# A change to a kernel

A Trainium2 kernel in raw Bass. Each change is traced through the code before it is run; then its result is given, and at the end why.

## The inputs

The reference program's inputs, by name, type and shape:

~~~text
L0_attn_a_x: float32 [4, 512, 128]
L0_attn_a_W: float32 [400, 128]
L0_attn_b_Wi: float32 [128, 128]
L0_attn_b_Wf: float32 [128, 128]
L0_attn_b_Wg: float32 [128, 128]
L0_attn_b_conv_i: float32 [128, 4]
L0_attn_b_conv_f: float32 [128, 4]
L0_attn_b_g_norm_weight: float32 [128]
L0_attn_b_Wo: float32 [128, 128]
L0_ffn_gate_w: float32 [8, 128]
L0_ffn_expert_bias: float32 [8]
L0_ffn_w1: float32 [8, 128, 352]
L0_ffn_w2: float32 [8, 352, 128]
L0_ffn_w3: float32 [8, 128, 352]
~~~

## The kernel

This version passes the check below. Parts that the changes do not touch are left out, as marked.

~~~python
from contextlib import ExitStack
import concourse.bass as bass
from concourse import mybir
F32 = mybir.dt.float32
BF16 = mybir.dt.bfloat16
I32 = mybir.dt.int32
U32 = mybir.dt.uint32
ALU = mybir.AluOpType
ACT = mybir.ActivationFunctionType
AX = mybir.AxisListType
ADD, SUB, MUL = ALU.add, ALU.subtract, ALU.mult
P = 128
B, T, C = 4, 512, 128
NT = B * T // P
TB = T // P
H, HS = 16, 8
VW = HS + 1
GH = 4
NG = H // GH
GROUPS = B * NG
NE, HID = 8, 352
HC = [(0, 128), (128, 128), (256, 96)]
HP = P * len(HC)
TOPK = 2
HT = NT // 2
JOBS = 24
LN_EPS = 1e-5
LOG_EPS = 1e-7
CONV_K = 4
NEG = -1e30
OFF = [(i, j) for i in range(1, TB) for j in range(i)]
PAIR = {ij: n for n, ij in enumerate(OFF + [(j, j) for j in range(TB)])}
NOFF = len(OFF)
UNITS = 10
def unit_plan():
    plan = []
    for r in range(0, GH, 2):
        plan += [("diag", r), ("far", r), ("diag", r + 1), ("far", r + 1), ("mid", r)]
    return plan
PLAN = unit_plan()
def block_at(r, i, j):
    if i == j:
        return PLAN.index(("diag", r)), P * j
    if j == 1:
        return PLAN.index(("mid", r - r % 2)), 256 * (r % 2) + P * (i - 2)
    u = PLAN.index(("far", r))
    return (u, P * (i - 1)) if j == 0 else (u, 384)
def build(nc, x, W, Wi, Wf, Wg, conv_i, conv_f, gnw, Wo, gate_w, ebias, w1, w2, w3, out):
    x_rows = x.rearrange("b (t p) c -> p (b t) c", p=P)
    out_rows = out.rearrange("b (t p) c -> p (b t) c", p=P)
    xr = [nc.dram_tensor(f"routed_rows{hf}", [JOBS * P, C], F32, kind="Internal").ap() for hf in range(2)]
    parts_d = nc.dram_tensor("parts", [2, 2, H, 5, HS, T], BF16, kind="Internal").ap()
    gates_d = nc.dram_tensor("gates", [2, 2, H, 3, T], BF16, kind="Internal").ap()
    yr = [nc.dram_tensor(f"routed_out{hf}", [JOBS * P, C], F32, kind="Internal").ap() for hf in range(2)]
    with ExitStack() as ctx:
        def sb(name, shape, dt=F32):
            return ctx.enter_context(nc.sbuf_tensor(name, shape, dt))
        def sem(name):
            return ctx.enter_context(nc.semaphore(name))
        ps = ctx.enter_context(nc.psum_tensor("ps", [P, 8, 512], F32))
# ... lines 61 to 74 left out
        WT = sb("WT", [P, 3 * C + H])
# ... lines 76 to 97 left out
        s_xTp = sem("s_xTp")
        s_xT = sem("s_xT")
        s_out = sem("s_out")
        count = {"dve": 0, "act": 0, "pool": 0}
        def link(ins, sems={"dve": s_dve, "act": s_act, "pool": s_pool}, engs={"dve": nc.vector, "act": nc.scalar, "pool": nc.gpsimd}, who="dve"):
            count[who] += 1
            ins.then_inc(sems[who], 1)
            engs[who].wait_ge(sems[who], count[who])
        def bc(ap, shape):
            return ap.to_broadcast(shape)
        def norm_stats(n, hf):
            v = nc.vector
            t = range(HT * hf, HT * hf + HT)
            for i in t:
                ins = v.bn_stats(st6[:, i, :], xt[:, i, :])
            link(ins)
            for i in t:
                ins = v.bn_aggr(mv[:, i, :], st6[:, i, :])
            ins.then_inc(s_var, 1)
        def norm_root(n, hf):
            g = nc.gpsimd
            t = slice(HT * hf, HT * hf + HT)
            g.wait_ge(s_var, 2 * n + hf + 1)
            link(g.tensor_scalar(lnv[:, t], mv[:, t, 1], LN_EPS, None, ADD), who="pool")
            g.tensor_tensor(lnr[:, t], lnv[:, t], mhalf[:, :], ALU.pow).then_inc(s_std, 1)
        def norm_apply(n, hf):
            v = nc.vector
            if n:
                v.wait_ge(s_xTp, 4 * n - 2 + 2 * hf)
            v.wait_ge(s_std, 2 * n + hf + 1)
            for i in range(HT * hf, HT * hf + HT):
                v.tensor_scalar(xh[:, i, :], xt[:, i, :], mv[:, i, 0:1], lnr[:, i:i + 1], SUB, MUL).then_inc(s_norm, 1)
        def turn_tensor(n, c, bank):
            pe = nc.tensor
            pe.wait_ge(s_norm, NT * n + 4 * c + 4)
            for k in range(4):
                i = 4 * c + k
                ins = pe.transpose(ps[:, bank, P * k:P * k + P], xh[:, i, :], ident[:, :])
            ins.then_inc(s_xTp, 1)
        def turn_scalar(n, c, bank):
            a = nc.scalar
            a.wait_ge(s_xTp, 4 * n + c + 1)
            a.activation(xT[:, 512 * c:512 * c + 512], ps[:, bank, :], ACT.Copy).then_inc(s_xT, 1)
        L8 = sb("L8", [P, HT, NE])
        V8 = sb("V8", [P, HT, NE])
        Q8 = sb("Q8", [P, HT, NE])
        oh = sb("oh", [P, TOPK, HT, NE])
        m1 = sb("m1", [P, HT])
        m2 = sb("m2", [P, HT])
        wts = sb("wts", [P, TOPK, HT])
        chosen = sb("chosen", [P, HT, NE], BF16)
        totE = sb("totE", [P, NE, HT])
# ... lines 150 to 152 left out
        ends = sb("ends", [P, NE])
        first = sb("first", [P, NE])
        cmp16 = sb("cmp16", [P, NE, HT])
        cmpj = sb("cmpj", [P, JOBS, NE])
        slotf = sb("slotf", [P, TOPK, HT])
        slots = sb("slots", [P, 2, TOPK, HT], U32)
        jobf = sb("jobf", [P, JOBS])
        job_expert = sb("job_expert", [P, 2, JOBS], I32)
        room = sb("room", [P, (2 * B + B) * T])
        qk = room[:, 0:2 * B * T].rearrange("p (n b t) -> p n b t", n=2, b=B)
        GT = room[0:H, 2 * B * T:3 * B * T].rearrange("p (b t) -> p b t", b=B)
# ... lines 164 to 168 left out
        def asb(name, shape, dt=F32):
            return att.enter_context(nc.sbuf_tensor(name, shape, dt))
# ... lines 171 to 173 left out
        PP = asb("PP", [P, 2, UNITS, 512])
# ... lines 175 to 190 left out
        QS = asb("QS", [102, 2, 8, T], BF16)
        KS = asb("KS", [102, 2, 8, T], BF16)
        A = asb("A", [P, 4, 512])
        E = asb("E", [P, 4, 512])
        OT = asb("OT", [P, 7, P])
        tmp = asb("tmp", [P, 3, GH, VW])
        YS = asb("YS", [P, TB, H, VW])
        rn = asb("rn", [P, TB, H])
# ... lines 199 to 232 left out
        s_OT = sem("s_OT")
        s_Y = sem("s_Y")
        s_xa = sem("s_xa")
        BK_S, BK_D, BK_OFF, BK_DIA, BK_T = 0, 3, 5, 6, 7
        NCONST = 13
        PARTS, GPARTS = 9, 5
        STACKS = 16 * 8
        STORES = 16 * 10
        def proj_sync():
            sp = nc.sync
            for b in range(B):
                sp.dma_start(xt[:, TB * b:TB * b + TB, :], x_rows[:, TB * b:TB * b + TB, :]).then_inc(s_x, 16)
            sp.dma_start(Wrows[:, :, :], W[0:3 * C, :].rearrange("(n p) c -> p n c", p=P)).then_inc(s_w, 16)
            sp.dma_start(Wgr[:, :], W[3 * C:3 * C + H, :]).then_inc(s_w, 16)
            sp.dma_start(gwr[:, :], gate_w).then_inc(s_w, 16)
            sp.dma_start(ebt[:, :], ebias.partition_broadcast(P)).then_inc(s_eb, 16)
        def fill_sync():
            sp = nc.sync
            sp.wait_ge(s_const, 4)
            for t in (QS, KS):
                rows96 = t[72:96].rearrange("p s h t -> p (s h t)").bitcast(F32).rearrange("p (n c) -> p n c", c=C)
                sp.dma_start(rows96, bc(zeros[0:24, :].unsqueeze(1), [24, rows96.shape[1], C])).then_inc(s_fill, 16)
                gates = t[96:102].rearrange("p s h (n c) -> p (s h n) c", c=P)
                sp.dma_start(gates, bc(onesb[0:6, :].unsqueeze(1), [6, gates.shape[1], P])).then_inc(s_fill, 16)
        def clear_sync():
            sp = nc.sync
            sp.wait_ge(s_const, NCONST)
            for hf in range(2):
                sp.dma_start(xr[hf].rearrange("(p n) c -> p n c", p=P),
                             bc(zeros[:, :].unsqueeze(1), [P, JOBS, C])).then_inc(s_zero, 16)
        def stack_sync(n):
# ... lines 264 to 276 left out
            if n >= 2:
                sp.wait_ge(s_S, UNITS * 2 * (n - 1))
            heads = slice(8 * half, 8 * half + 8)
            for k in range(3):
# ... lines 281 to 290 left out
            def part1(t, v):
                link(g.memset(t[:], v), who="pool")
            def triangle(t, op, fill, base, pattern, cm):
                g.affine_select(out=t[:], in_=t[:], compare_op=op, fill=fill, base=base,
                                pattern=pattern, channel_multiplier=cm).then_inc(s_const, 1)
# ... lines 296 to 321 left out
        def bound_pool(hf):
            g = nc.gpsimd
            g.wait_ge(s_mx, 4 * (hf + 1))
            b2 = slice(2 * hf, 2 * hf + 2)
            g.partition_all_reduce(mxa[:, b2, :].rearrange("p b n -> p (b n)"), mx[:, b2, :].rearrange("p b n -> p (b n)"),
                                   P, bass.bass_isa.ReduceOp.max).then_inc(s_mxa, 1)
        def weights_tensor():
            pe = nc.tensor
            pe.wait_ge(s_const, 1)
            pe.wait_ge(s_w, 48)
            for n in range(3):
                pe.transpose(ps[:, 7, P * n:P * n + P], Wrows[:, n, :], ident[:, :])
            pe.transpose(ps[:, 7, 3 * P:3 * P + H], Wgr[:, :], ident[0:H, 0:H])
            pe.transpose(ps[:, 7, 3 * P + H:3 * P + H + NE], gwr[:, :], ident[0:NE, 0:NE]).then_inc(s_wT, 1)
# ... lines 336 to 392 left out
        def gates_scalar(hf):
            a = nc.scalar
            t = slice(HT * hf, HT * hf + HT)
            a.wait_ge(s_vz, 4 * (hf + 1))
            link(a.activation(az[:, t], z[:, t], ACT.Abs), who="act")
            link(a.activation(az[:, t], az[:, t], ACT.Exp, scale=-1.0), who="act")
            a.activation(az[:, t], az[:, t], ACT.Ln, bias=1.0).then_inc(s_l, 1)
        def decays_scalar(hf):
            a = nc.scalar
            b2 = slice(2 * hf, 2 * hf + 2)
            a.wait_ge(s_dif, hf + 1)
            a.activation(dec[:, b2], dec[:, b2], ACT.Exp).then_inc(s_exp, 1)
            a.activation(rowf[:, b2, 1:TB, :], rowf[:, b2, 1:TB, :], ACT.Exp).then_inc(s_exp, 1)
        def gates_vector(hf):
# ... lines 407 to 409 left out
            v.wait_ge(s_l, hf + 1)
            v.scalar_tensor_tensor(lg[:, t], z[:, t], 0.0, az[:, t], ALU.min, SUB).then_inc(s_lg, 1)
            v.wait_ge(s_gp, hf + 1)
            own, whole = (ps[:, 6, o:o + HT * H].rearrange("p (b t h) -> p b t h", b=2, t=TB) for o in (0, HT * H))
# ... lines 414 to 424 left out
        def gate_rows_vector(b):
            v = nc.vector
            v.wait_ge(s_gTp, b + 1)
            v.tensor_copy(GT[:, b, :], ps[0:H, 7, :]).then_inc(s_gT, 1)
        def bound_vector(hf):
            v = nc.vector
            for b in range(2 * hf, 2 * hf + 2):
                for n in range(2):
                    v.wait_ge(s_qk, 2 * b + n + 1)
                    v.tensor_reduce(mx[:, b, n:n + 1], qk[:, n, b, :], AX.X, ALU.max, apply_absolute_value=True).then_inc(s_mx, 1)
        def bound_scale_vector(hf):
            v = nc.vector
            b2 = slice(2 * hf, 2 * hf + 2)
            v.wait_ge(s_mxa, hf + 1)
            link(v.tensor_scalar(mxa[:, b2, :], mxa[:, b2, :], 1e-8, None, MUL))
            link(v.tensor_tensor(fs[:, b2], mxa[:, b2, 0], mxa[:, b2, 1], MUL))
            link(v.tensor_scalar(fs[:, b2], fs[:, b2], 1e-20, 1e30, ALU.max, ALU.min))
            link(v.reciprocal(fs[:, b2], fs[:, b2]))
            link(v.tensor_scalar(fs[:, b2], fs[:, b2], 1.25, 1.0, MUL, ALU.min))
            v.tensor_scalar(feps[:, b2], fs[:, b2], LOG_EPS, None, MUL).then_inc(s_fs, 1)
        def parts_vector(b, step):
# ... lines 446 to 462 left out
                for n in range(2):
                    v.tensor_copy(pt[:, n, 1, :], rest[:, n, :]).then_inc(s_part, 1)
            elif step == 4:
                v.wait_ge(s_part, done + 7)
                for n in range(2):
                    v.tensor_tensor(pt[:, n, 2, :], rest[:, n, :], pt[:, n, 1, :], SUB).then_inc(s_part, 1)
            elif step == 5:
                if b:
                    v.wait_ge(s_store, STORES * b)
                v.wait_ge(s_gT, b + 1)
                v.tensor_copy(gp[:, 0, 0, :], GT[:, b, :]).then_inc(s_gpart, 1)
            elif step == 6:
                v.wait_ge(s_gpart, gdone + 1)
                v.tensor_tensor(gr[:, :], GT[:, b, :], gp[:, 0, 0, :], SUB).then_inc(s_gpart, 1)
            elif step == 7:
                v.wait_ge(s_gpart, gdone + 2)
                v.tensor_copy(gp[:, 0, 1, :], gr[:, :]).then_inc(s_gpart, 1)
            elif step == 8:
                v.wait_ge(s_gpart, gdone + 3)
                v.tensor_tensor(gp[:, 0, 2, :], gr[:, :], gp[:, 0, 1, :], SUB).then_inc(s_gpart, 1)
            elif step == 9:
                v.wait_ge(s_gpart, gdone + 4)
                v.tensor_scalar(gp[:, 1, :, :], gp[:, 0, :, :], -1.0, None, MUL).then_inc(s_gpart, 1)
        def decayed_pool(b, n):
            g = nc.gpsimd
            if n == 0:
                g.wait_ge(s_exp, 2 * (b // 2) + 2)
                g.wait_ge(s_vz, 2 * b + 2)
                if b >= 2:
                    g.wait_ge(s_pv, UNITS * NG * (b - 1))
            j = (OFF + [(k, k) for k in range(TB)])[n][1]
            if n < NOFF:
                g.tensor_tensor(vp[:, b % 2, n, :, :], va[:, TB * b + j, :, :],
                                bc(dec[:, b, n, :].unsqueeze(2), [P, H, VW]), MUL).then_inc(s_vp, 1)
            else:
                g.tensor_copy(vp[:, b % 2, n, :, :], va[:, TB * b + j, :, :]).then_inc(s_vp, 1)
        LAG = 4
        LAST = UNITS * (GROUPS + 2) + LAG + 4
        def at(U, offset, stage, width=1):
            G, n = divmod(U - offset, UNITS)
            if 0 <= G < GROUPS and n < width:
                stage(G, n)
        def scores_tensor(G, u):
            pe = nc.tensor
            b, g = divmod(G, NG)
            n, half = 2 * b + g // 2, g % 2
            slot = n % 2
            kind, r = PLAN[u]
            U = UNITS * G + u
            if u == 0 and half == 0:
                pe.wait_ge(s_stack[slot], STACKS * (b + 1))
            if U >= 3:
                pe.wait_ge(s_A, U - 2)
            bank = ps[:, BK_S + U % 3, :]
            def block(col, width, r, j, t0):
                h = 4 * half + r
                return pe.matmul(bank[:, col:col + width], KS[0:96, slot, h, P * j:P * j + P],
                                 QS[0:96, slot, h, t0:t0 + width], start=True, stop=True)
            if kind == "diag":
                for j in range(TB):
                    ins = block(P * j, P, r, j, P * j)
            elif kind == "far":
                block(0, 384, r, 0, P)
                ins = block(384, P, r, 2, 3 * P)
            else:
                block(0, 256, r, 1, 2 * P)
                ins = block(256, 256, r + 1, 1, 2 * P)
            ins.then_inc(s_S, 1)
            if kind == "diag":
                hh = GH * G + r
                if hh >= 2:
                    pe.wait_ge(s_E, hh - 1)
                h = 4 * half + r
                dst = ps[:, BK_D + hh % 2, :]
                for j in range(TB):
                    pe.matmul(dst[:, P * j:P * j + P], KS[96:102, slot, h, P * j:P * j + P], QS[96:102, slot, h, P * j:P * j + P],
                              start=(j == 0), stop=False, skip_group_check=True)
                pe.matmul(dst, identb[:, :], negmask[:, :, :].rearrange("p j t -> p (j t)"), start=False, stop=True,
                          skip_group_check=True).then_inc(s_D, 1)
        def sums_tensor(G, n):
            pe = nc.tensor
            b, g = divmod(G, NG)
            i, j = (OFF + [(k, k) for k in range(TB)])[n]
            if n == 0:
                pe.wait_ge(s_vp, len(PAIR) * (b + 1))
                pe.wait_ge(s_Q, UNITS * (G + 1))
                if G:
                    pe.wait_ge(s_Oo, G)
            if n == NOFF:
                pe.wait_ge(s_PD, GH * (G + 1))
                if G:
                    pe.wait_ge(s_Od, G)
            bank = BK_OFF if i != j else BK_DIA
            for r in range(GH):
                u, col = block_at(r, i, j)
                ins = pe.matmul(ps[32 * r:32 * r + VW, bank, P * i:P * i + P], vp[:, b % 2, n, GH * g + r, :],
                                PP[:, G % 2, u, col:col + P], start=(n in (0, NOFF)), stop=False, skip_group_check=True)
            ins.then_inc(s_pv, 1)
        def turn_sums_tensor(G, part2):
            pe = nc.tensor
            if part2:
                pe.wait_ge(s_Y, 2 * G + 1)
                pe.wait_ge(s_Od, G + 1)
            else:
                pe.wait_ge(s_Oo, G + 1)
                if G:
                    pe.wait_ge(s_Y, 2 * G)
            for k in range(4) if part2 else range(3):
                ins = pe.transpose(ps[:, BK_T, P * k:P * k + P], OT[:, (3 if part2 else 0) + k, :], ident[:, :])
            ins.then_inc(s_OT, 1)
        def heads_tensor():
            pe = nc.tensor
            pe.wait_ge(s_gT, B)
            pe.wait_ge(s_vz, 2 * B)
            pe.wait_ge(s_zb, 2)
            pe.wait_ge(s_fill, 64)
            pe.wait_ge(s_const, 8)
            for U in range(LAST):
                if U < UNITS * GROUPS:
                    scores_tensor(*divmod(U, UNITS))
                at(U, UNITS + LAG, lambda G, n: sums_tensor(G, n), UNITS)
                at(U, 2 * UNITS + LAG, lambda G, n: turn_sums_tensor(G, False))
                at(U, 2 * UNITS + LAG + 4, lambda G, n: turn_sums_tensor(G, True))
                prepare_heads_tensor(U)
        def heads_vector():
            v = nc.vector
            v.wait_ge(s_vz, 2 * B)
            for k in (BK_OFF, BK_DIA):
                v.memset(ps[:, k, :], 0.0).then_inc(s_zb, 1)
            for U in range(LAST):
                if U < UNITS * GROUPS:
                    v.wait_ge(s_S, U + 1)
                    if U >= 4:
                        v.wait_ge(s_Q, U - 3)
                    v.tensor_scalar(A[:, U % 4, :].bitcast(I32), ps[:, BK_S + U % 3, :].bitcast(I32),
                                    0x7fffffff, None, ALU.bitwise_and).then_inc(s_A, 1)
                at(U, 2 * UNITS + LAG + 1, lambda G, n: combine_vector(G, False))
                at(U, 2 * UNITS + LAG + 5, lambda G, n: combine_vector(G, True))
                b, k = divmod(U - 1, UNITS * NG)
                if b + 1 < B and k % 2 == 0 and k < 20:
                    parts_vector(b + 1, k // 2)
                for stage in stages_at(IN_HEADS, U):
                    prepare_vector(0, stage)
        def combine_vector(G, part2):
            v = nc.vector
            b, g = divmod(G, NG)
            v.wait_ge(s_OT, 2 * G + 1 + part2)
            turned = ps[:, BK_T, :].rearrange("p (k r c) -> p k r c", r=GH, c=32)[:, :, :, 0:VW]
            hs = slice(GH * g, GH * g + GH)
            if not part2:
                v.tensor_tensor(tmp[:], turned[:, 0:3], bc(rowf[:, b, 1:TB, hs].unsqueeze(3), [P, 3, GH, VW]), MUL).then_inc(s_Y, 1)
                return
            v.wait_ge(s_Y, 2 * G + 1)
            link(v.tensor_copy(YS[:, 0, hs, :], turned[:, 0]))
            v.tensor_tensor(YS[:, 1:TB, hs, :], turned[:, 1:4], tmp[:], ADD).then_inc(s_Y, 1)
            v.wait_ge(s_Y, 2 * G + 2)
            if g == NG - 1:
                link(v.reciprocal(rn[:, :, :], YS[:, :, :, HS]))
                link(v.tensor_tensor(YS[:, :, :, 0:HS], YS[:, :, :, 0:HS], bc(rn[:, :, :].unsqueeze(3), [P, TB, H, HS]), MUL))
                xb = xt[:, TB * b:TB * b + TB, :].rearrange("p t (h d) -> p t h d", h=H)
                v.tensor_tensor(xb, xb, YS[:, :, :, 0:HS], ADD).then_inc(s_xa, 1)
                v.wait_ge(s_xa, b + 1)
        def square_scalar(G, u):
            a = nc.scalar
            b = G // NG
            U = UNITS * G + u
            a.wait_ge(s_A, U + 1)
            if G >= 2 and u == 0:
                a.wait_ge(s_pv, UNITS * (G - 1))
            a.activation(PP[:, G % 2, u, :], A[:, U % 4, :], ACT.Square, bias=feps[:, b:b + 1]).then_inc(s_Q, 1)
        def gate_scalar(G, r):
            a = nc.scalar
            hh = GH * G + r
            a.wait_ge(s_D, hh + 1)
            if hh >= 4:
                a.wait_ge(s_PD, hh - 3)
            a.activation(E[:, hh % 4, :], ps[:, BK_D + hh % 2, :], ACT.Exp).then_inc(s_E, 1)
        def take_sums_scalar(G, diagonal):
            a = nc.scalar
            a.wait_ge(s_pv, UNITS * G + (UNITS if diagonal else NOFF))
            if G:
                a.wait_ge(s_OT, 2 * G - 1 + diagonal)
            if diagonal:
                a.activation(OT[:, 3:7, :].rearrange("p k t -> p (k t)"), ps[:, BK_DIA, :], ACT.Copy).then_inc(s_Od, 1)
            else:
                a.activation(OT[:, 0:3, :].rearrange("p k t -> p (k t)"), ps[:, BK_OFF, P:512], ACT.Copy).then_inc(s_Oo, 1)
        def heads_scalar():
            a = nc.scalar
            a.wait_ge(s_fs, 2)
            for U in range(LAST):
                at(U, 2 * UNITS + LAG - 4, lambda G, n: take_sums_scalar(G, False))
                if U < UNITS * GROUPS:
                    G, u = divmod(U, UNITS)
                    if PLAN[u][0] == "diag":
                        gate_scalar(G, PLAN[u][1])
                    square_scalar(G, u)
                at(U, 2 * UNITS + LAG, lambda G, n: take_sums_scalar(G, True))
                for stage in stages_at(IN_HEADS, U):
                    prepare_scalar(0, stage)
        def heads_pool():
            g = nc.gpsimd
            for G in range(GROUPS):
                for r in range(GH):
                    u = PLAN.index(("diag", r))
                    hh = GH * G + r
                    g.wait_ge(s_E, hh + 1)
                    g.wait_ge(s_Q, UNITS * G + u + 1)
                    w = PP[:, G % 2, u, :]
                    g.tensor_tensor(w, w, E[:, hh % 4, :], MUL).then_inc(s_PD, 1)
                    prepare_heads_pool(UNITS * G + u)
                    n = GH * (G % NG) + r - GH - 2
                    if 0 <= n < len(PAIR) and G // NG + 1 < B:
                        decayed_pool(G // NG + 1, n)
        att.close()
        rows = sb("rows", [P, 4, C])
        rowsT = sb("rowsT", [P, 2, P])
        silu = sb("silu", [P, 2, HP])
        hid = sb("hid", [P, 2, HP])
        ysb = sb("ysb", [P, 4, C])
        wj = sb("wj", [P, 4, 2, HP])
        s_ww = sem("s_ww")
        s_lgp = sem("s_lgp")
        s_rd = sem("s_rd")
        s_re = sem("s_re")
        s_M = sem("s_M")
        s_rank = sem("s_rank")
        s_slot = sem("s_slot")
        s_job = sem("s_job")
        s_rk = sem("s_rk")
        s_scat = [sem("s_scat0"), sem("s_scat1")]
        s_row = [sem(f"s_row{k}") for k in range(4)]
        s_rTp = sem("s_rTp")
        s_rT = sem("s_rT")
        s_AB = sem("s_AB")
        s_silu = sem("s_silu")
        s_hid = sem("s_hid")
        s_pad = sem("s_pad")
        s_wj = sem("s_wj")
        s_yp = sem("s_yp")
        s_y = sem("s_y")
        s_yst = [sem(f"s_yst{k}") for k in range(4)]
        s_gat = [sem(f"s_gat{k}") for k in range(B)]
        s_xm = sem("s_xm")
        PJ = JOBS // 4
        def weights_sync():
            sp = nc.sync
            sp.wait_ge(s_part, PARTS * B)
            sp.wait_ge(s_gpart, GPARTS * B)
            sp.dma_start(w13[:, :, 0, 0:HID], w1.rearrange("e c h -> c e h")).then_inc(s_ww, 16)
            sp.dma_start(w13[:, :, 1, 0:HID], w3.rearrange("e c h -> c e h")).then_inc(s_ww, 16)
            sp.wait_ge(s_store, STORES * B)
            for k, (h0, hw) in enumerate(HC):
                sp.dma_start(w2s[0:hw, :, k, :], w2[:, h0:h0 + hw, :].rearrange("e p c -> p e c")).then_inc(s_ww, 16)
        IN_HEADS = {"stats": 100, "apply": 105, "turn0": 111, "turn1": 121, "logits": 131, "softmax": 132, "exp": 133,
                    "top": 135, "first": 136, "second": 138, "ranks": 141, "slots": 142, "experts": 143, "scale": 145}
        IN_JOBS = {"stats": 0, "apply": 1, "turn0": 3, "turn1": 4, "logits": 5, "softmax": 5, "exp": 6, "top": 7,
                   "first": 7, "second": 8, "ranks": 9, "slots": 10, "experts": 11, "scale": 11}
        LO = 3
        def prep_bank(m):
            return ps[:, BK_T if m == 0 else 4, :]
        def prepare_tensor(m, stage, U=None):
            pe = nc.tensor
            n, hf = 1 + 2 * (m // 2), m % 2
            first_turn = 4 * n + 2 * hf
            if m == 0 and stage in ("turn0", "turn1", "logits", "ranks"):
                pe.wait_ge(s_Y, 2 * ((U - 2 * UNITS - LAG - 5) // UNITS + 1))
            if stage == "turn0":
                if m:
                    pe.wait_ge(s_rk, m)
                if m == 2:
                    pe.wait_ge(s_xT, 12)
                turn_tensor(n, 2 * hf, BK_T if m == 0 else 4)
            if stage == "turn1":
                pe.wait_ge(s_xT, first_turn + 1)
                turn_tensor(n, 2 * hf + 1, BK_T if m == 0 else 4)
            if stage == "logits":
                pe.wait_ge(s_xT, first_turn + 2)
                for i in range(HT):
                    ii = HT * hf + i
                    ins = pe.matmul(prep_bank(m)[:, NE * i:NE * i + NE], xT[:, P * ii:P * ii + P], gwT[:, :], start=True, stop=True)
                ins.then_inc(s_lgp, 1)
            if stage == "ranks":
                pe.wait_ge(s_M, m + 1)
                pe.wait_ge(s_const, NCONST)
                flat = chosen[:].rearrange("p t e -> p (t e)")
                pe.matmul(prep_bank(m)[:, 0:64], trib[:, :], flat, start=True, stop=True)
                pe.matmul(prep_bank(m)[:, 64:128], onesb[:, :], flat, start=True, stop=True).then_inc(s_rank, 1)
        def prepare_heads_tensor(U):
            for stage, place in IN_HEADS.items():
                if U == place:
                    prepare_tensor(0, stage, U)
            for stage, sem_, c in (("turn0", s_xT, 5), ("turn1", s_xT, 6), ("logits", s_rd, 1), ("ranks", s_rk, 1)):
                if U == IN_HEADS[stage] + 2:
                    nc.tensor.wait_ge(sem_, c)
        def prepare_scalar(m, stage):
            a = nc.scalar
            n, hf = 1 + 2 * (m // 2), m % 2
            if stage in ("turn0", "turn1"):
                turn_scalar(n, 2 * hf + int(stage[-1]), BK_T if m == 0 else 4)
            if stage == "exp":
                a.wait_ge(s_rd, m + 1)
                a.activation(L8[:], L8[:], ACT.Exp).then_inc(s_re, 1)
        def stages_at(places, s):
            return [stage for stage, place in places.items() if place == s]
        def prepare_vector(m, stage):
            v = nc.vector
            n, hf = 1 + 2 * (m // 2), m % 2
            ht = slice(HT * hf, HT * hf + HT)
            def e8(ap):
                return bc(ap.unsqueeze(2), [P, HT, NE])
            def iom():
                return bc(iom8[:, :].unsqueeze(1), [P, HT, NE])
            if stage == "stats":
                if m >= 2:
                    v.wait_ge(s_xr, HT * (hf + 1))
                norm_stats(n, hf)
            if stage == "apply":
                norm_apply(n, hf)
            if stage == "softmax":
                v.wait_ge(s_lgp, m + 1)
                if m == 0:
                    v.wait_ge(s_eb, 16)
                    v.wait_ge(s_const, NCONST)
                lgt = prep_bank(m)[:, 0:64].rearrange("p (t e) -> p t e", e=NE)
                link(v.tensor_reduce(m1[:, :], lgt, AX.X, ALU.max))
                v.tensor_tensor(L8[:], lgt, e8(m1[:, :]), SUB).then_inc(s_rd, 1)
            if stage == "top":
                v.wait_ge(s_re, m + 1)
                link(v.tensor_reduce(m1[:, :], L8[:], AX.X, ADD))
                link(v.reciprocal(m1[:, :], m1[:, :]))
                link(v.tensor_tensor(L8[:], L8[:], e8(m1[:, :]), MUL))
                link(v.tensor_tensor(V8[:], L8[:], bc(ebt[:, :].unsqueeze(1), [P, HT, NE]), ADD))
            for k in range(TOPK):
                if stage != ("first", "second")[k]:
                    continue
                link(v.tensor_reduce(m1[:, :], V8[:], AX.X, ALU.max))
                link(v.tensor_tensor(Q8[:], V8[:], e8(m1[:, :]), ALU.is_equal))
                link(v.tensor_tensor(Q8[:], Q8[:], iom(), MUL))
                link(v.tensor_reduce(m2[:, :], Q8[:], AX.X, ALU.min))
                link(v.tensor_tensor(oh[:, k], iom(), e8(m2[:, :]), ALU.is_equal))
                if k == 0:
                    link(v.scalar_tensor_tensor(V8[:], oh[:, 0], NEG, V8[:], MUL, ADD))
                else:
                    v.tensor_tensor(chosen[:], oh[:, 0], oh[:, 1], ADD).then_inc(s_M, 1)
                link(v.tensor_tensor(Q8[:], oh[:, k], L8[:], MUL))
                link(v.tensor_reduce(wts[:, k, :], Q8[:], AX.X, ADD))
            if stage == "slots":
                v.wait_ge(s_rank, m + 1)
                rank = prep_bank(m)[:, 0:64].rearrange("p (t e) -> p t e", e=NE)
                tot = prep_bank(m)[:, 64:128].rearrange("p (t e) -> p e t", e=NE)
                v.tensor_copy(base[:], rank)
                v.tensor_copy(totE[:], tot).then_inc(s_rk, 1)
                v.wait_ge(s_rk, m + 1)
                link(v.tensor_tensor_scan(cumE[:].rearrange("p e t -> p (e t)"), carry1[:].rearrange("p e t -> p (e t)"),
                                          totE[:].rearrange("p e t -> p (e t)"), 0.0, MUL, ADD))
                link(v.tensor_tensor(cmp16[:], bc(cumE[:, :, HT - 1:HT], [P, NE, HT]), bc(io128[:, :].unsqueeze(1), [P, NE, HT]), ALU.is_gt))
                link(v.tensor_reduce(tiles[:, :], cmp16[:], AX.X, ADD))
                link(v.tensor_tensor_scan(ends[:, :], ones[:, 0:NE], tiles[:, :], 0.0, MUL, ADD))
                link(v.tensor_tensor(first[:, :], ends[:, :], tiles[:, :], SUB))
                link(v.tensor_scalar(first[:, :], first[:, :], float(P), None, MUL))
                link(v.tensor_tensor(cumE[:], cumE[:], totE[:], SUB))
                link(v.tensor_tensor(cumE[:], cumE[:], bc(first[:, :].unsqueeze(2), [P, NE, HT]), ADD))
                link(v.tensor_tensor(base[:], base[:], cumE[:].rearrange("p e t -> p t e"), ADD))
            if stage == "experts":
                for k in range(TOPK):
                    link(v.tensor_tensor(Q8[:], oh[:, k], base[:], MUL))
                    link(v.tensor_reduce(slotf[:, k, :], Q8[:], AX.X, ADD))
                if m >= 2:
                    v.wait_ge(s_xm, m - 1)
                link(v.tensor_copy(slots[:, hf], slotf[:]))
                link(v.tensor_tensor(cmpj[:], bc(iojob[:, :].unsqueeze(2), [P, JOBS, NE]), bc(ends[:, :].unsqueeze(1), [P, JOBS, NE]), ALU.is_ge))
                link(v.tensor_reduce(jobf[:, :], cmpj[:], AX.X, ADD))
                link(v.tensor_scalar(jobf[:, :], jobf[:, :], float(NE - 1), None, ALU.min))
                v.tensor_copy(job_expert[:, hf, :], jobf[:, :]).then_inc(s_job, 1)
            if stage == "scale":
                for k in range(TOPK):
                    v.tensor_tensor(xs[k][:, ht, :], xh[:, ht, :], bc(wts[:, k, :].unsqueeze(2), [P, HT, C]), MUL).then_inc(s_slot, 1)
        def pad_pool():
            g = nc.gpsimd
            g.wait_ge(s_part, PARTS * B)
            g.wait_ge(s_gpart, GPARTS * B)
            g.memset(w13[:, :, :, HID:HP], 0.0).then_inc(s_pad, 1)
        def prepare_heads_pool(U):
            if U == UNITS * 10 + 2:
                norm_root(1, 0)
            if U >= UNITS * 14 + 7:
                turn = GH * (U // UNITS - 14) + [u for u in range(UNITS) if PLAN[u][0] == "diag"].index(U % UNITS) - 3
                for r in range(4 * turn, min(4 * turn + 4, TOPK * HT)):
                    scatter_pool(0, *divmod(r, TOPK), first=(r == 0))
        def scatters_pool(m, part=None):
            for r in range(TOPK * HT) if part is None else range(HT * part, HT * part + HT):
                scatter_pool(m, *divmod(r, TOPK), first=(r == 0))
        def scatter_pool(m, i, k, first):
            g, hf = nc.gpsimd, m % 2
            if first:
                g.wait_ge(s_slot, TOPK * (m + 1))
                g.wait_ge(s_job, m + 1)
                g.wait_ge(s_zero, 32)
            g.indirect_dma_start(xr[hf], bass.IndirectOffsetOnAxis(ap=slots[:, hf, k, i:i + 1], axis=0),
                                 xs[k][:, HT * hf + i, :], None).then_inc(s_scat[hf], 16)
        def gather_pool(m):
            g, hf = nc.gpsimd, m % 2
            for k in range(4):
                g.wait_ge(s_yst[k], 16 * PJ * (m + 1))
            for i in range(HT):
                for k in range(TOPK):
                    g.indirect_dma_start(xs[k][:, HT * hf + i, :], None, yr[hf],
                                         bass.IndirectOffsetOnAxis(ap=slots[:, hf, k, i:i + 1], axis=0)).then_inc(s_gat[2 * hf + i // TB], 16)
        def add_vector(m):
            v, hf = nc.vector, m % 2
            for b in range(2 * hf, 2 * hf + 2):
                t = slice(TB * b, TB * b + TB)
                v.wait_ge(s_gat[b], 16 * TOPK * TB * (m // 2 + 1))
                link(v.tensor_tensor(xh[:, t, :], xs[0][:, t, :], xh[:, t, :], ADD))
                ins = v.tensor_tensor(xt[:, t, :], xt[:, t, :], xh[:, t, :], ADD)
            ins.then_inc(s_xm, 1)
            v.wait_ge(s_xm, m + 1)
        def looped(eng, step, lo, hi, last):
            for s in range(4 * lo):
                step(s // 4, s % 4, s)
            with eng.Fori(lo, hi) as q:
                for k in range(4):
                    step(q, k, None)
            for s in range(4 * hi, last + 1):
                step(s // 4, s % 4, s)
        def before(q, k, d):
            return (q - (d - k + 3) // 4, (k - d) % 4)
        def after(q, k):
            return (q, k + 1) if k < 3 else (q + 1, 0)
        def jobs_sync(m):
            sp = nc.sync
            hf = m % 2
            sp.wait_ge(s_scat[hf], 16 * TOPK * HT * (m // 2 + 1))
            def load(q, k):
                sp.wait_ge(s_rTp, JOBS * m + 4 * q + k - 3)
                sp.dma_start(rows[:, k, :], xr[hf][bass.ds((4 * q + k) * P, P), :]).then_inc(s_row[k], 16)
            def store(q, k):
                sp.wait_ge(s_y, JOBS * m + 4 * q + k + 1)
                sp.dma_start(yr[hf][bass.ds((4 * q + k) * P, P), :], ysb[:, k, :]).then_inc(s_yst[k], 16)
            def step(q, k, s):
                if s is None or s < JOBS:
                    if s is None or m or s >= 4:
                        load(q, k)
                    else:
                        sp.dma_start(rows[:, k, :], xr[hf][P * k:P * k + P, :]).then_inc(s_row[k], 16)
                if s is None or s >= 5:
                    store(*before(q, k, 5))
            looped(sp, step, 2, PJ, JOBS + 4)
        def jobs_tensor(m):
            pe = nc.tensor
            hf = m % 2
            pe.wait_ge(s_job, m + 1)
            if m == 0:
                pe.wait_ge(s_ww, 16 * 5)
            def turn(q, k):
                J = JOBS * m + 4 * q + k
                pe.wait_ge(s_row[k], 16 * (PJ * m + q + 1))
                if m or not isinstance(J, int) or J >= 2:
                    pe.wait_ge(s_rT, J - 1)
                pe.transpose(ps[:, 5 + k % 2, 0:P], rows[:, k, :], ident[:, :]).then_inc(s_rTp, 1)
            def up(q, k):
                J = JOBS * m + 4 * q + k
                pe.wait_ge(s_wj, J + 1)
                pe.wait_ge(s_rT, J + 1)
                if m or not isinstance(J, int) or J >= 2:
                    pe.wait_ge(s_hid, J - 1)
                for w in range(2):
                    for c in range(len(HC)):
                        ins = pe.matmul(ps[:, 2 * (k % 2) + w, P * c:P * c + P],
                                        wj[:, k, w, P * c:P * c + P], rowsT[:, k % 2, :],
                                        start=True, stop=True)
                    ins.then_inc(s_AB, 1)
            def down(q, k):
                e = pe.value_load(job_expert[0:1, hf, bass.ds(4 * q + k, 1)], min_val=0, max_val=NE - 1)
                J = JOBS * m + 4 * q + k
                pe.wait_ge(s_hid, J + 1)
                if m or not isinstance(J, int) or J >= 1:
                    pe.wait_ge(s_y, J)
                for c, (h0, hw) in enumerate(HC):
                    ins = pe.matmul(ps[:, 7, 0:P], hid[0:hw, k % 2, P * c:P * c + P], w2s[0:hw, bass.ds(e, 1), c, :].squeeze(1),
                                    start=(c == 0), stop=(c == len(HC) - 1))
                ins.then_inc(s_yp, 1)
            def step(q, k, s):
                for stage in stages_at(IN_JOBS, s) if hf == 0 else []:
                    prepare_tensor(m + 1, stage)
                if m == 1 and s in (JOBS - 2, JOBS):
                    turn_rec_tensor((s - JOBS + 2) // 2)
                if s is None or s < JOBS - 1:
                    turn(*after(q, k))
                if s is None or s < JOBS:
                    up(q, k)
                if s is None or 1 <= s:
                    down(*before(q, k, 1))
            turn(0, 0)
            looped(pe, step, 1 if hf else LO, PJ - 2 if m == 1 else PJ - 1, JOBS)
        def jobs_scalar(m):
            a, hf = nc.scalar, m % 2
            def take_rows(q, k):
                J = JOBS * m + 4 * q + k
                a.wait_ge(s_rTp, J + 1)
                if m or not isinstance(J, int) or J >= 2:
                    a.wait_ge(s_AB, 2 * (J - 1))
                a.activation(rowsT[:, k % 2, :], ps[:, 5 + k % 2, 0:P], ACT.Copy).then_inc(s_rT, 1)
            def gate(q, k):
                J = JOBS * m + 4 * q + k
                a.wait_ge(s_AB, 2 * J + 1)
                if m or not isinstance(J, int) or J >= 2:
                    a.wait_ge(s_hid, J - 1)
                a.activation(silu[:, k % 2, :], ps[:, 2 * (k % 2), 0:HP], ACT.Silu).then_inc(s_silu, 1)
            def take_out(q, k):
                J = JOBS * m + 4 * q + k
                a.wait_ge(s_yp, J + 1)
                if m or not isinstance(J, int) or J >= 4:
                    a.wait_ge(s_yst[k], 16 * (PJ * m + q))
                a.activation(ysb[:, k, :], ps[:, 7, 0:P], ACT.Copy).then_inc(s_y, 1)
            def step(q, k, s):
                for stage in stages_at(IN_JOBS, s) if hf == 0 else []:
                    prepare_scalar(m + 1, stage)
                if m == 1 and s in (JOBS - 2, JOBS):
                    turn_scalar(2, (s - JOBS + 2) // 2, REC_T)
                if s is None or s < JOBS - 1:
                    take_rows(*after(q, k))
                if s is None or s < JOBS:
                    gate(q, k)
                if s is None or s >= 1:
                    take_out(*before(q, k, 1))
            take_rows(0, 0)
            looped(a, step, 1 if hf else LO, PJ - 2 if m == 1 else PJ - 1, JOBS)
        def jobs_vector(m):
            v = nc.vector
            hf = m % 2
            def take_weights(q, k):
                e = v.value_load(job_expert[0:1, hf, bass.ds(4 * q + k, 1)], min_val=0, max_val=NE - 1)
                J = JOBS * m + 4 * q + k
                if m or not isinstance(J, int) or J >= 4:
                    v.wait_ge(s_AB, 2 * (J - 3))
                v.tensor_copy(wj[:, k, :, :].rearrange("p w h -> p (w h)"),
                              w13[:, bass.ds(e, 1), :, :].rearrange("p e w h -> p (e w h)")).then_inc(s_wj, 1)
            def mix(q, k):
                J = JOBS * m + 4 * q + k
                v.wait_ge(s_silu, J + 1)
                v.wait_ge(s_AB, 2 * J + 2)
                if m or not isinstance(J, int) or J >= 2:
                    v.wait_ge(s_yp, J - 1)
                v.tensor_tensor(hid[:, k % 2, :], silu[:, k % 2, :], ps[:, 2 * (k % 2) + 1, 0:HP], MUL).then_inc(s_hid, 1)
            def step(q, k, s):
                if s is None or s < JOBS - 2:
                    take_weights(*after(*after(q, k)))
                mix(q, k)
                for stage in stages_at(IN_JOBS, s) if hf == 0 else []:
                    prepare_vector(m + 1, stage)
                if m == 1 and s == JOBS - 8:
                    add_vector(0)
                if m == 1 and s == JOBS - 6:
                    norm_stats(2, 0)
                if m == 1 and s == JOBS - 4:
                    norm_apply(2, 0)
            v.wait_ge(s_job, m + 1)
            if m == 0:
                v.wait_ge(s_ww, 16 * 5)
                v.wait_ge(s_pad, 1)
            take_weights(0, 0)
            take_weights(0, 1)
            looped(v, step, 1 if hf else LO, PJ - 2 if m == 1 else PJ - 1, JOBS - 1)
        win = sb("win", [P, 3, C])
        wout = sb("wout", [P, C])
        cw = sb("cw", [P, 2, C, CONV_K])
        wtap = sb("wtap", [P, 2, CONV_K, C])
        gn = sb("gn", [P, 1])
        sg = sb("sg", [P, 2, 4, T])
        gi = sb("gi", [P, 2, T])
        rec = sb("rec", [P, 2, T])
        gg = sb("gg", [P, 2, T])
        osq = sb("osq", [P, 2, T])
        og = sb("og", [P, 2, T])
        osb = sb("osb", [P, 2, T])
        msq = sb("msq", [P, B, TB])
        rms = sb("rms", [P, B, TB])
# ... lines 1041 to 1054 left out
        def rec_sync():
            sp = nc.sync
            for k, w in enumerate((Wf, Wi, Wg)):
                sp.dma_start(win[:, k, :], w).then_inc(s_wh, 16)
            sp.dma_start(wout[:, :], Wo).then_inc(s_wh, 16)
            for k, w in enumerate((conv_f, conv_i)):
                sp.dma_start(cw[:, k, :, :].rearrange("p c n -> p (c n)"), w.rearrange("c n -> (c n)").partition_broadcast(P)).then_inc(s_wh, 16)
            sp.dma_start(gn[:, :], gnw.rearrange("(d a) -> d a", a=1)).then_inc(s_wh, 16)
        def taps_pool():
            g = nc.gpsimd
            g.wait_ge(s_wh, 16 * 7)
            for k in range(2):
                for tap in range(CONV_K):
                    g.tensor_tensor(wtap[:, k, tap, :], win[:, k, :], cw[:, k, :, tap], MUL).then_inc(s_wtap, 1)
        def raw_bank(b, k):
            return ps[:, 5 * (b % 2) + k, :]
        REC_T = 4
        def turn_rec_tensor(b):
            pe = nc.tensor
            if b:
                pe.wait_ge(s_xT, 8 + b)
            else:
                pe.wait_ge(s_rk, 2)
            turn_tensor(2, b, REC_T)
# ... lines 1079 to 1092 left out
        def finish_tensor(b):
            pe = nc.tensor
            pe.wait_ge(s_og, b + 1)
            pe.wait_ge(s_osq, b + 1)
            for t in range(TB):
                pe.matmul(raw_bank(b, 1)[:, P * t:P * t + P], og[:, b % 2, P * t:P * t + P], wout[:, :], start=True, stop=True)
            for t in range(TB):
                ins = pe.matmul(raw_bank(b, 0)[:, t:t + 1], osq[:, b % 2, P * t:P * t + P], ones[:, 0:1], start=True, stop=True)
            ins.then_inc(s_ho, 1)
        def sigmoids_scalar(b):
            a = nc.scalar
            a.wait_ge(s_raw, 3 * b + 1)
            if b >= 2:
                a.wait_ge(s_rec, b - 1)
                a.wait_ge(s_gg, b - 1)
            a.activation(sg[:, b % 2, 1, :], raw_bank(b, 0), ACT.Sigmoid, scale=-1.0).then_inc(s_sig, 1)
            a.activation(sg[:, b % 2, 0, :], raw_bank(b, 0), ACT.Sigmoid).then_inc(s_sig, 1)
            a.wait_ge(s_raw, 3 * b + 2)
            a.activation(sg[:, b % 2, 2, :], raw_bank(b, 1), ACT.Sigmoid).then_inc(s_sig, 1)
            a.wait_ge(s_raw, 3 * b + 3)
            a.activation(sg[:, b % 2, 3, :], raw_bank(b, 2), ACT.Sigmoid).then_inc(s_sig, 1)
        def squares_scalar(b):
            a = nc.scalar
            a.wait_ge(s_rec, b + 1)
            if b >= 2:
                a.wait_ge(s_ho, b - 1)
            a.activation(osq[:, b % 2, :], rec[:, b % 2, :], ACT.Square).then_inc(s_osq, 1)
        def take_output_scalar(b):
            a = nc.scalar
            a.wait_ge(s_ho, b + 1)
            if b >= 2:
                a.wait_ge(s_xr, TB * (b - 1))
            a.activation(osb[:, b % 2, :], raw_bank(b, 1), ACT.Copy).then_inc(s_osb, 1)
        def recur_vector(b):
            v = nc.vector
            v.wait_ge(s_sig, 4 * b + 3)
            link(v.tensor_tensor(gi[:, b % 2, :], raw_bank(b, 1), sg[:, b % 2, 2, :], MUL))
            v.tensor_tensor(gi[:, b % 2, :], gi[:, b % 2, :], sg[:, b % 2, 1, :], MUL).then_inc(s_gi, 1)
            v.wait_ge(s_gi, b + 1)
            if b >= 2:
                v.wait_ge(s_osq, b - 1)
                v.wait_ge(s_og, b - 1)
            v.tensor_tensor_scan(rec[:, b % 2, :], sg[:, b % 2, 0, :], gi[:, b % 2, :], 0.0, MUL, ADD).then_inc(s_rec, 1)
            v.wait_ge(s_sig, 4 * b + 4)
            v.scalar_tensor_tensor(gg[:, b % 2, :], raw_bank(b, 2), gn[:, 0:1], sg[:, b % 2, 3, :], MUL, MUL).then_inc(s_gg, 1)
        def output_vector(b):
            v = nc.vector
            v.wait_ge(s_ho, b + 1)
            v.tensor_scalar(msq[:, b, :], raw_bank(b, 0)[:, 0:TB], 1.0 / C, LN_EPS, MUL, ADD).then_inc(s_ms, 1)
            v.wait_ge(s_rt, b + 1)
            v.wait_ge(s_osb, b + 1)
            for t in range(TB):
                i = TB * b + t
                v.scalar_tensor_tensor(xt[:, i, :], osb[:, b % 2, P * t:P * t + P], rms[:, b, t:t + 1], xt[:, i, :], MUL, ADD).then_inc(s_xr, 1)
        def product_pool(b):
            g = nc.gpsimd
            g.wait_ge(s_gg, b + 1)
            g.wait_ge(s_rec, b + 1)
            if b >= 2:
                g.wait_ge(s_ho, b - 1)
            g.tensor_tensor(og[:, b % 2, :], rec[:, b % 2, :], gg[:, b % 2, :], MUL).then_inc(s_og, 1)
        def rms_pool(b):
            g = nc.gpsimd
            g.wait_ge(s_ms, b + 1)
            g.tensor_tensor(rms[:, b, :], msq[:, b, :], mhalf[:, 0:TB], ALU.pow).then_inc(s_rt, 1)
# ... lines 1158 to 1204 left out
        def _(a):
# ... lines 1206 to 1221 left out
            sigmoids_scalar(2)
            prepare_scalar(2, "turn0")
            prepare_scalar(2, "turn1")
            prepare_scalar(2, "exp")
            sigmoids_scalar(3)
            for b in (2, 3):
# ... lines 1228 to 1232 left out
        def _(pe):
# ... lines 1234 to 1248 left out
            project_tensor(2)
            prepare_tensor(2, "turn0")
            prepare_tensor(2, "turn1")
            prepare_tensor(2, "logits")
            project_tensor(3)
            prepare_tensor(2, "ranks")
            finish_tensor(2)
            finish_tensor(3)
# ... lines 1257 to 1261 left out
        def _(v):
# ... lines 1263 to 1287 left out
            output_vector(1)
            for stage in ("stats", "apply"):
                prepare_vector(2, stage)
            recur_vector(2)
            for stage in ("softmax", "top", "first", "second", "slots"):
                prepare_vector(2, stage)
            recur_vector(3)
            for stage in ("experts", "scale"):
                prepare_vector(2, stage)
            output_vector(2)
# ... lines 1298 to 1302 left out
_INS = ['L0_attn_a_x', 'L0_attn_a_W', 'L0_attn_b_Wi', 'L0_attn_b_Wf', 'L0_attn_b_Wg', 'L0_attn_b_conv_i',
        'L0_attn_b_conv_f', 'L0_attn_b_g_norm_weight', 'L0_attn_b_Wo', 'L0_ffn_gate_w', 'L0_ffn_expert_bias',
        'L0_ffn_w1', 'L0_ffn_w2', 'L0_ffn_w3']
def kernel(**inputs):
# ... lines 1307 to 1312 left out
    for name in _INS:
        a = _np.ascontiguousarray(inputs[name])
        arrays[f"in_{name}_dram"] = a
        args.append(nc.dram_tensor(f"in_{name}_dram", a.shape, _mybir.dt.from_np(a.dtype), kind="ExternalInput").ap())
    args.append(nc.dram_tensor("out_0_dram", (B, T, C), F32, kind="ExternalOutput").ap())
# ... lines 1318 to 1321 left out
~~~

## The check

Each version is built for the chip and then run in the instruction-level simulator with its race detector on. The run must end, and the outputs must be finite and agree with the reference within bounds. A version can fail by a data race, a semaphore race, a deadlock, NaN or inf, wrong values, a read of memory that it has not written, or a refusal by the build. The simulator fills memory that was never written with NaN and refuses most reads of bytes that still belong to an earlier tile. The race detector takes semaphore waits and drains, with what follows from them, as order. Queue order serves between TensorE's matmuls and transposes, except in the row-tile case below; on another engine it does not order a compute instruction's write after an earlier compute instruction's read, whatever the distance. It also counts as data races, when nothing orders them, two engines on one PSUM bank and 32-partition quadrant, reads included; two matmuls from different row tiles of one tiling mode into one bank and quadrant; and two Pool instructions in which different Q7 cores both read or both write the same 16 partitions, the cores being counted from each operand's start partition. A wait on an engine's compute instruction covers its earlier compute instructions. Most reads of SBUF or PSUM bytes last written under another tensor's name are refused, padding included.

## Change 1, to the kernel above

~~~diff
--- before.py
+++ after.py
@@ -650,6 +650,8 @@
             a = nc.scalar
             a.wait_ge(s_fs, 2)
             for U in range(LAST):
+                for stage in stages_at(IN_HEADS, U):
+                    prepare_scalar(0, stage)
                 at(U, 2 * UNITS + LAG - 4, lambda G, n: take_sums_scalar(G, False))
                 if U < UNITS * GROUPS:
                     G, u = divmod(U, UNITS)
@@ -657,8 +659,6 @@
                         gate_scalar(G, PLAN[u][1])
                     square_scalar(G, u)
                 at(U, 2 * UNITS + LAG, lambda G, n: take_sums_scalar(G, True))
-                for stage in stages_at(IN_HEADS, U):
-                    prepare_scalar(0, stage)
         def heads_pool():
             g = nc.gpsimd
             for G in range(GROUPS):
@@ -713,8 +713,8 @@
             sp.wait_ge(s_store, STORES * B)
             for k, (h0, hw) in enumerate(HC):
                 sp.dma_start(w2s[0:hw, :, k, :], w2[:, h0:h0 + hw, :].rearrange("e p c -> p e c")).then_inc(s_ww, 16)
-        IN_HEADS = {"stats": 100, "apply": 105, "turn0": 111, "turn1": 121, "logits": 131, "softmax": 132, "exp": 133,
-                    "top": 135, "first": 136, "second": 138, "ranks": 141, "slots": 142, "experts": 143, "scale": 145}
+        IN_HEADS = {"stats": 100, "apply": 105, "turn0": 110, "turn1": 112, "logits": 120, "softmax": 121, "exp": 122,
+                    "top": 123, "first": 124, "second": 126, "ranks": 130, "slots": 131, "experts": 132, "scale": 134}
         IN_JOBS = {"stats": 0, "apply": 1, "turn0": 3, "turn1": 4, "logits": 5, "softmax": 5, "exp": 6, "top": 7,
                    "first": 7, "second": 8, "ranks": 9, "slots": 10, "experts": 11, "scale": 11}
         LO = 3
@@ -845,9 +845,9 @@
         def prepare_heads_pool(U):
             if U == UNITS * 10 + 2:
                 norm_root(1, 0)
-            if U >= UNITS * 14 + 7:
-                turn = GH * (U // UNITS - 14) + [u for u in range(UNITS) if PLAN[u][0] == "diag"].index(U % UNITS) - 3
-                for r in range(4 * turn, min(4 * turn + 4, TOPK * HT)):
+            if U >= UNITS * 13 + 7:
+                turn = GH * (U // UNITS - 13) + [u for u in range(UNITS) if PLAN[u][0] == "diag"].index(U % UNITS) - 3
+                for r in range(2 * turn, min(2 * turn + 2, TOPK * HT)):
                     scatter_pool(0, *divmod(r, TOPK), first=(r == 0))
         def scatters_pool(m, part=None):
             for r in range(TOPK * HT) if part is None else range(HT * part, HT * part + HT):
~~~

### Trace

1. The diff, hunk by hunk.
 - heads_scalar: the stage loop (`prepare_scalar(0, stage)`) moves from the end of each U trip to its start. It touches PSUM bank BK_T = 7, xT, L8, s_xTp, s_xT, s_rd and s_re.
 - IN_HEADS: every stage from turn0 on moves earlier (turn0 111→110, turn1 121→112, logits 131→120, …, scale 145→134). It touches bank 7, xT, L8, V8, chosen, slots, and the `+ 2` waits in prepare_heads_tensor.
 - prepare_heads_pool: scatters start at U = 137, two per turn instead of four.

2. Scalar move: could it deadlock? At U=110 scalar waits `s_xTp >= 4*1+0+1 = 5` before `take_sums_scalar(9, False)`. PE turn0 at U=110 waits `s_norm >= 20` (vector, U=105) and `s_Y >= 2*((110-29)//10+1) = 18` (combine(8, True), vector U=109). Earlier at U=110, PE needs s_A >= 108, s_E >= 43 (hh=42, scalar U=105), s_PD >= 40 (Pool U=97) and s_Od >= 9 (scalar U=104). All of these precede scalar's U=110. For turn1, scalar at U=112 needs PE's U=112, whose scores need only s_A >= 110 and s_E >= 44 (hh=43, U=107). No cycle closes.

3. Bank 7 users. turn_sums_tensor(G, False) runs on PE at U = 24+10G, and (G, True) at 28+10G. The vector combines follow at 25+10G and 29+10G. The preparation's use of the bank must therefore be over between U = 29+10G and 34+10G. For G=8 and 9 that window runs from 109 to 114.

4. turn0 at 110: PE writes bank 7 after s_Y >= 18, which covers combine(8, True)'s reads. Scalar reads it into xT and raises s_xT to 5. turn1 at 112 waits `s_xT, first_turn + 1` = 5 before its transposes. That hand-over is ordered.

5. turn1 at 112: PE writes bank 7 and raises s_xTp to 6. Scalar's `a.activation(xT[...], ps[:, bank, :], ACT.Copy).then_inc(s_xT, 1)` reads it and raises s_xT to 6. Does PE wait for that before group 9's turn at U=114? The wait for 6 is made at `U == IN_HEADS["turn1"] + 2` = 114, inside prepare_heads_tensor. In heads_tensor's trip that call comes last, after `at(U, 2 * UNITS + LAG, ... turn_sums_tensor(G, False))`, which fires at 114 for G=9. Old placing: turn1 at 121, wait at 123, turn at 124; the wait then came first. Now it comes after the writes.

6. Could another PE wait cover scalar's read? The PE waits from turn1 to those transposes are:
 - U=113: scores (far) wait s_A >= 111; sums(9, 9) waits for nothing.
 - U=114: scores (mid) wait s_A >= 112, which is vector's U=111; that trip in turn asks s_Q >= 108.
 - U=114: sums(10, 0) waits s_vp, s_Q >= 110 (square of U=109) and s_Oo >= 10.
 - turn_sums(9, False) waits s_Oo >= 10 and s_Y >= 18.
 s_Oo reaches 10 in take_sums_scalar(9, False), scalar trip U=110. Scalar's turn1 copy stands at the start of trip 112, after square(111), whose increment is s_Q = 112. None of these waits reaches it. So PE's transposes of OT into `ps[:, BK_T, ...]` columns 0:384 are unordered with scalar's read of the whole bank 7. The Trainium skill's PSUM page says a TensorE write and a ScalarE access of one bank and quadrant are not arbitrated, and colliding reads return wrong data.

7. Remaining stages. logits at 120: s_Y >= 20 (combine(9, True), vector U=119). Softmax reads at vector 121; PE waits s_rd at 122, before the turn at 124. ranks at 130: s_Y >= 22, s_M from vector 126; slots reads at 131 and PE waits s_rk at 132, before 134. Both windows close. exp at scalar 122 waits s_rd from vector 121, which asks of scalar only s_Q >= 118.

8. Pool: U=137 gives turn = 0+3-3 = 0, so r = 0, 1, with first=True for r = 0, waiting s_slot >= 2 and s_job >= 1 (vector 134, 132). U=140, 142, 145, 147 give turns 1 to 4; 150, 152, 155 give 5 to 7, ending at r=15. U=157 gives turn 8, an empty range. All 16 scatters are issued, so s_scat's count holds.

9. Weighing: no deadlock and no missing scatter. The s_xT >= 6 wait comes after the bank 7 overwrite at U=114, and nothing else orders scalar's read with PE's write. The missing order is there on every schedule, so the race detector should report it; damaged xT values would only be a later consequence. The forecast is a data race on PSUM bank 7.

Verdict before the run: it fails with a data race (chance of passing: 4 in 100).

### Result

The version failed with a data race.

~~~text
PsumBankConflict: PSUM bank conflict (core 0): Activation READ(ps) and the earlier PE WRITE(ps) both use PSUM bank 7, partitions 0-31, and nothing orders them: the earlier instruction is PE instruction #1095 and engine Activation is only synchronized with PE instructions through #1086.
Prior Instruction I-4551 :  PE Matmult out=[dt.float32@ps_set+3840:[[4096, 128], [1, 128]]] in=[dt.float32@ident_set:[[128, 128], [1, 128]], dt.float32@OT_set+256:[[896, 128], [1, 128]]] start_tensor_calc=True stop_tensor_calc=True is_transpose=True tile_size=(128, 128) tile_position=(0, 0)  update:S[s_OT]++1
Current Instruction I-2042 : ACT Activation wait:S[s_xTp]>=6 out=[dt.float32@xT_set+512:[[2048, 128], [1, 512]]] in=[dt.float32@ps_set+3584:[[4096, 128], [1, 512]], 0, 1, 0] func=ActivationFunctionType.Copy  update:S[s_xT]++1
~~~

## Trying a fix

Steps 5 and 6 found it. PE #1095 is group 9's transpose of `OT_set+256` into bank 7 at U=114. Activation's read under `s_xTp>=6` is turn1's copy, known only through #1086. Its `s_xT` wait follows; turn1 at 111 puts it at 113, before that write.

~~~diff
--- before.py
+++ after.py
@@ -714,5 +714,5 @@
             for k, (h0, hw) in enumerate(HC):
                 sp.dma_start(w2s[0:hw, :, k, :], w2[:, h0:h0 + hw, :].rearrange("e p c -> p e c")).then_inc(s_ww, 16)
-        IN_HEADS = {"stats": 100, "apply": 105, "turn0": 110, "turn1": 112, "logits": 120, "softmax": 121, "exp": 122,
+        IN_HEADS = {"stats": 100, "apply": 105, "turn0": 110, "turn1": 111, "logits": 120, "softmax": 121, "exp": 122,
                     "top": 123, "first": 124, "second": 126, "ranks": 130, "slots": 131, "experts": 132, "scale": 134}
         IN_JOBS = {"stats": 0, "apply": 1, "turn0": 3, "turn1": 4, "logits": 5, "softmax": 5, "exp": 6, "top": 7,
~~~

PE now waits for `s_xT` 6 at the end of U=113, ahead of group 9's transposes. At 111 turn1 still waits for `s_xT` 5, which scalar gives at the start of trip 110, and for `s_Y` 18 from vector trip 109, so these two waits close no cycle. All counts stay. The logits and ranks windows close by 122 and 132, before 124 and 134. The remaining risk is a hidden fault of the earlier stages in left-out lines, such as the storage of `xs`. Chance of passing: 88 in 100.

The patched version passed the check.

The pass confirms that `"turn1": 111` orders the copy before group 9's transposes. The patch cures the fault, though it was not run on a chip. It gives up one trip of spacing: turn1 now follows turn0 directly, one trip ahead of the change's 112. The forecast's worry about the storage of `xs` rested on left-out lines, and no fault showed there. The earlier scatters and the scalar move were not tested alone.

## Why change 1 failed

A bank lent between two uses must be handed back by a wait that stands before the next writer in queue order. The old places gave that: the wait's trip came ahead of the turn's. On a chip, by the PSUM page, nothing arbitrates or stalls, and colliding readers mostly get wrong data. Even without overlap in time, OT sums could replace rows not yet copied. Whether timing on a chip allows it was not run.

The trace in hindsight. The verdict was right, and steps 5 and 6 decided it: one places the wait too late, the other shows that no other PE wait reaches the copy. Step 6's list leaves out the repeated wait for s_xT 5 that turn0's entry makes at the end of trip 112, and that wait does not reach the copy either. The failing run did not test the scatter finding of step 8, but the patched version passed with the scalar move and the scatter hunk unchanged.

To carry over. When stages that share a PSUM bank are moved to other trips, recompute at which trip, and where within that trip, the releasing wait stands against the bank's next writer.
